# A change to a kernel

A Trainium2 kernel in raw Bass. Each change is traced through the code before it is run; then its result is given, and at the end why.

## The inputs

From the reference program:

~~~python
kernel_name = 'mk_gnn_resnorm_d2_gnn_r8_408538'
_drawn_inputs = setup_inputs
def setup_inputs(seed: int=0):
    np.random.seed(seed)
    _w = jnp.asarray
    def _rec_inputs():
        import jax
        import jax.numpy as jnp
        _gk = jax.random.key(seed)
        x = -0.000202 + 1 * jax.random.normal(jax.random.fold_in(_gk, 1), (12500, 128), jnp.float32)
        src = jax.random.randint(jax.random.fold_in(_gk, 2), (200000,), 0, 12500, jnp.int32)
        dst = jnp.minimum((12500 * jax.random.uniform(jax.random.fold_in(_gk, 3), (200000,)) ** 2.0).astype(jnp.int32), 99999)
        _o = jnp.argsort(dst, stable=True)
        src = src[_o]
        dst = dst[_o]
        return (x, src, dst)
    x, src, dst = _rec_inputs()
    def _L0_gnn_setup():
        import jax, jax.numpy as jnp
        import numpy as np
        N_NODES = 6250
        N_EDGES = 100000
        D = 128
        L = 3
        key = jax.random.key(seed)
        ks = jax.random.split(key, 8)
        h = jax.random.normal(ks[0], (N_NODES, D), dtype=jnp.float32)
        src = jax.random.randint(ks[1], (N_EDGES,), 0, N_NODES, dtype=jnp.int32)
        dst = jax.random.randint(ks[2], (N_EDGES,), 0, N_NODES, dtype=jnp.int32)
        w_scale = 0.05
        W1 = jax.random.normal(ks[3], (L, D, D), dtype=jnp.float32) * w_scale
        b1 = jnp.zeros((L, D), dtype=jnp.float32)
        W2 = jax.random.normal(ks[4], (L, D, D), dtype=jnp.float32) * w_scale
        b2 = jnp.zeros((L, D), dtype=jnp.float32)
        eps = jnp.zeros((L,), dtype=jnp.float32)
        return {'h': h, 'src': src, 'dst': dst, 'W1': W1, 'b1': b1, 'W2': W2, 'b2': b2, 'eps': eps}
    _L0_gnn_all = _L0_gnn_setup()
    _L0_gnn_in = {k: v for k, v in _L0_gnn_all.items() if k in ('W1', 'b1', 'W2', 'b2', 'eps')}
    del _L0_gnn_all
    def _L1_gnn_setup():
        import jax, jax.numpy as jnp
        import numpy as np
        N_NODES = 2500
        N_EDGES = 80000
        CHANNEL = 128
        LEAKY_ALPHA = 0.2
        key = jax.random.key(seed)
        k_h, k_w, k_a, k_s, k_d = jax.random.split(key, 5)
        C = CHANNEL
        h = jax.random.normal(k_h, (N_NODES, C), dtype=jnp.float32)
        w = jax.random.normal(k_w, (2 * C, C), dtype=jnp.float32) * np.sqrt(2.0 / (3 * C))
        a = jax.random.normal(k_a, (C, 1), dtype=jnp.float32) * np.sqrt(2.0 / (C + 1))
        src = jax.random.randint(k_s, (N_EDGES,), 0, N_NODES, dtype=jnp.int32)
        dst = jax.random.randint(k_d, (N_EDGES,), 0, N_NODES, dtype=jnp.int32)
        return {'h': h, 'w': w, 'a': a, 'src': src, 'dst': dst}
    _L1_gnn_all = _L1_gnn_setup()
    _L1_gnn_in = {k: v for k, v in _L1_gnn_all.items() if k in ('w', 'a')}
    del _L1_gnn_all
    return {'x': x, 'src': src, 'dst': dst, 'L0_gnn_W1': _L0_gnn_in['W1'], 'L0_gnn_b1': _L0_gnn_in['b1'], 'L0_gnn_W2': _L0_gnn_in['W2'], 'L0_gnn_b2': _L0_gnn_in['b2'], 'L0_gnn_eps': _L0_gnn_in['eps'], 'L1_gnn_w': _L1_gnn_in['w'], 'L1_gnn_a': _L1_gnn_in['a']}
def setup_inputs(seed=0):
    import zlib
    import numpy as np
    out = dict(_drawn_inputs(seed))
    spreads = {'L0_gnn_b1': (0.0, 0.1), 'L0_gnn_b2': (0.0, 0.1), 'L0_gnn_eps': (0.0, 2.0)}
    factors = {'L1_gnn_w': 4.339, 'L1_gnn_a': 4.181}
    for name, (base, spread) in spreads.items():
        noise = np.random.default_rng([zlib.crc32(name.encode()), seed]).standard_normal(out[name].shape)
        drawn = base * np.exp(spread * noise) if base else spread * noise
        out[name] = jnp.asarray(drawn.astype(out[name].dtype))
    for name, factor in factors.items():
        out[name] = (out[name] * factor).astype(out[name].dtype)
    return out
~~~

## The kernel

This version passes the check below. Parts that the changes do not touch are left out, as marked.

~~~python
from contextlib import ExitStack
import numpy as np
import concourse.bass as bass
from concourse import mybir
from concourse.alu_op_type import AluOpType as ALU
f32 = mybir.dt.float32
bf16 = mybir.dt.bfloat16
i32 = mybir.dt.int32
i16 = mybir.dt.int16
ACT = mybir.ActivationFunctionType
AX = mybir.AxisListType.X
PE_E, DVE_E, SP_E = mybir.EngineType.PE, mybir.EngineType.DVE, mybir.EngineType.SP
P = 128
D = 128
N = 12500
E = 200000
LAYERS = 3
C = 4
W = C * P
CHUNKS = -(-N // P)
NPAD = CHUNKS * P
BLOCKS = -(-CHUNKS // C)
LAST = BLOCKS - 1
C_LAST = CHUNKS - LAST * C
N_LAST = N - (CHUNKS - 1) * P
WINS = CHUNKS
ROWS = -(-E // P)
TPI = 16
HALF = TPI // 2
T = -(-(ROWS + WINS - 1) // TPI) * TPI
TURNS = T // TPI
GROUPS = T // HALF
RG = -(-T // P)
QROWS = RG * P
QPAD = QROWS * P
QUAD = 4
QUADS = TPI // QUAD
PAIRS = TPI // 2
BANKS = 4
PW = D + 1
ROW = PW + D
NEG_SLOPE = 0.2
LN_EPS = 1e-5
EP = 125
EC = E // EP
PP, PC = 112, 116
HI = CHUNKS
LAYER_A, LAYER_B = LAYERS, LAYERS + 1
LOOKED = (0, 1, 2, 3, 4, 5, 6, 7)
HOT_POOL = (1, 3, 5, 7)
HOT_ACT = (0, 2, 4, 6)
LOOKS = len(LOOKED)
LO_HOTS = 2
AHEAD = 8
LAP = AHEAD * HALF
LAPS = T // LAP
# ... lines 57 to 59 left out
    def __init__(self, eng, sem):
        self.eng, self.sem, self.base, self.k, self.outer = eng, sem, 0, 0, []
    def add(self, ins):
        ins.then_inc(self.sem, 1)
        self.k += 1
    def wait(self):
        self.eng.wait_ge(self.sem, self.base + self.k)
    def enter(self, turn, per_turn):
        self.outer.append((self.base, self.k, per_turn))
        self.base, self.k = self.base + self.k + turn * per_turn, 0
    def leave(self, turns):
        base, k, per_turn = self.outer.pop()
        assert self.k == per_turn, f"a turn adds {self.k}, not {per_turn}"
        self.base, self.k = base, k + turns * per_turn
def gnn(nc, x, src, dst, w1, b1, w2, b2, eps, w, a, out):
    ctx = ExitStack()
    with ctx:
        def sb(name, shape, dt):
            return ctx.enter_context(nc.sbuf_tensor(name, shape, dt))
        def sem(name):
            return ctx.enter_context(nc.semaphore(name))
        def sems(name, n):
            return [sem(f"{name}{i}") for i in range(n)]
        ds = bass.ds
        edge_src = nc.dram_tensor("edge_src", (QROWS, P), i32).ap()
        edge_dst = nc.dram_tensor("edge_dst", (QROWS, P), i32).ap()
        rel_rows = nc.dram_tensor("rel_rows", (QROWS, P), i16).ap()
        lo_rows = nc.dram_tensor("lo_rows", (QROWS, P), i16).ap()
        tile_info = nc.dram_tensor("tile_info", (RG, P), i32).ap()
        table_g = nc.dram_tensor("table_g", (NPAD, D), f32).ap()
        table_p = nc.dram_tensor("table_p", (NPAD, ROW), f32).ap()
        x1_of = nc.dram_tensor("x1_of", (QROWS, P, D), f32).ap()
# ... lines 92 to 94 left out
        def per_tile(at, dt=f32):
            return big[:, at:at + QROWS].bitcast(dt).rearrange("p (r e) -> p r e", r=RG)
        def per_tile16(at):
            return big[:, at:at + QROWS // 2].bitcast(i16).rearrange("p (r e) -> p r e", r=RG)
# ... lines 99 to 114 left out
        iota_i = big[:, pad_at + 2 * PC:pad_at + 2 * PC + P].bitcast(i32)
# ... lines 116 to 144 left out
        hot = sb("hot", [P, HALF, P], f32)
# ... lines 146 to 159 left out
        den_hot = work[:, 8 * W:8 * W + 8 * 2 * P].rearrange("p (s h n) -> p s h n", s=8, h=2)
# ... lines 161 to 168 left out
        iota_f = sb("iota_f", [P, P], f32)
# ... lines 170 to 177 left out
        def piece(n):
            taken[0] += n
            assert taken[0] <= 13 * W + 3 * C * ROW
            return work[:, taken[0] - n:taken[0]]
        ones = piece(P)
        before = piece(P)
# ... lines 184 to 214 left out
        b21 = sb("b21", [P, 2, D], f32)
        b2_last = sb("b2_last", [P, D], f32)
        w_pq = sb("w_pq", [P, 2 * PW], f32)
        a_08 = sb("a_08", [P, PW], f32)
        eps1 = sb("eps1", [P, LAYERS], f32)
        score = sb("score", [P, TPI], f32)
        inside = sb("inside", [P, TPI], f32)
        rel_turn = sb("rel_turn", [P, TPI], f32)
        outside = sb("outside", [P, TPI], f32)
        masked_s = sb("masked_s", [P, TPI], f32)
        exp_now = sb("exp_now", [P, TPI], f32)
        hilo_i = sb("hilo_i", [P, 2, TPI], i32)
        hilo = sb("hilo", [P, 2, TPI], f32)
        psum = ctx.enter_context(nc.psum_tensor("psum", [P, 8, W], f32))
        ps = [psum[:, i, :] for i in range(8)]
        den_ps = ps[4][:, 0:HI]
        const_in = sem("const_in")
        zeroed = sem("zeroed")
        nodes_in = sem("nodes_in")
        weights_in = sem("weights_in")
# ... lines 235 to 273 left out
        hot_ready = sem("hot_ready")
        rows_used = sem("rows_used")
        bank_free = sem("bank_free")
        added = sems("added", HALF)
# ... lines 278 to 299 left out
        pos_ready = sem("pos_ready")
        score_ready = sem("score_ready")
        masked = sem("masked")
        exp_ready = sem("exp_ready")
        exp_kept = sem("exp_kept")
        den_hot_ready = sem("den_hot_ready")
        den_added = sem("den_added")
# ... lines 307 to 309 left out
        lo_hot_ready = sem("lo_hot_ready")
# ... lines 311 to 323 left out
        CONSTS = 10
        WEIGHTS = 10
        DEN_AFTER_PAIR = {3: 0, 4: 1, 5: 2, 6: 3}
        DEN_AFTER_QUAD = {0: (0, 1), 1: (2, 3)}
        USED = TPI
        def stand_alone(eng):
            eng.sem_inc(passed, 1)
        def load_windows(first, engine, n=HALF):
            _, values = nc.values_load_multi_w_load_instructions(
                tile_win[0:1, ds(first, n)], engines=(engine,), min_val=0, max_val=WINS - 1,
                skip_runtime_bounds_check_because="a tile's window, by its making")
            return list(values)
        def n_chunks(b):
            return C_LAST if b == LAST else C
        def agg_chunk(c):
            return agg[:, c * D:(c + 1) * D]
        def agg_block(b):
            return agg[:, b * W:b * W + n_chunks(b) * D]
        def by_chunk(ap, n):
            return ap.rearrange("p (c d) -> p c d", c=n)
        def x_rows(ap, b):
            if b != LAST:
                return [(slice(0, P), slice(0, C), ap[b * W:(b + 1) * W, :].rearrange("(c p) d -> p c d", p=P))]
            n0 = LAST * W
            n1 = n0 + (C_LAST - 1) * P
            return [(slice(0, P), slice(0, C_LAST - 1), ap[n0:n1, :].rearrange("(c p) d -> p c d", p=P)),
                    (slice(0, N_LAST), slice(C_LAST - 1, C_LAST), ap[n1:N, :].rearrange("(c p) d -> p c d", c=1))]
        def table_block(table, b):
            n = n_chunks(b)
            return table[b * W:b * W + n * P, :].rearrange("(c p) f -> p c f", p=P)
        def uses(b, k):
            return b // k
        def x_parts(b):
            return 2 if b == LAST else 1
        def gathers(no, turn):
            return 16 * (no * TURNS + turn + 1)
        def laps(no, lap):
            return 16 * (no * LAPS + lap + 1)
        def flip(eng, bank, rows_in, n):
            for c in range(n):
                ins = eng.transpose(bank[:, c * P:(c + 1) * P], rows_in(c), ident[:, :])
            return ins
# ... lines 366 to 390 left out
            def stage(lane, group):
                sp.dma_start(idx_now[:, lane * HALF:(lane + 1) * HALF], src_t[:, ds(group * HALF, HALF)]).then_inc(staged[lane], 16)
            def stage_first():
                for lane in range(AHEAD):
                    stage(lane, lane)
            def stage_ahead(no):
                with sp.Fori(0, LAPS - 1) as i:
                    for lane in range(AHEAD):
                        sp.wait_ge(rows_used, USED + no * T + i * LAP + (lane + 1) * HALF)
                        stage(lane, (i + 1) * AHEAD + lane)
                for lane in range(AHEAD):
                    sp.wait_ge(rows_used, USED + no * T + (LAPS - 1) * LAP + (lane + 1) * HALF)
                    stage(lane, lane)
            def keep_half(turn, h):
                for q in range(2 * h, 2 * h + 2):
                    for j in range(q * QUAD, (q + 1) * QUAD):
                        sp.wait_ge(row_in[j], gathers(LAYER_A, turn))
                    sp.dma_start(x1_of[ds(turn * TPI + q * QUAD, QUAD), :, :].rearrange("r e d -> e r d"),
                                 slots[:, q * QUAD:(q + 1) * QUAD, PW:ROW]).then_inc(kept[h], 16)
            def release(group_turn, h):
                sp.wait_ge(kept[h], 32 * (group_turn + 1))
                stand_alone(sp)
                sp.wait_ge(rows_used, USED + LAYER_A * T + group_turn * TPI + (h + 1) * HALF)
                sp.sem_inc(free, 1)
# ... lines 415 to 427 left out
            def store_g(stage_no, b):
                s = b % 2
                sp.wait_ge(g_rows_done, stage_no * BLOCKS + b + 1)
                sp.dma_start(table_block(table_g, b), g_rows[:, s, 0:n_chunks(b), :]).then_inc(table_out[s], 16)
            def load_x(b):
                for p, c, rows_of_x in x_rows(x, b):
                    sp.dma_start(x_in[p, b % 3, c, :], rows_of_x).then_inc(x_loaded[b % 3], 16)
# ... lines 435 to 461 left out
            def load_quad(q, turn):
                sp.dma_start(slots[:, q * QUAD:(q + 1) * QUAD, 0:D],
                             x1_of[ds(turn * TPI + q * QUAD, QUAD), :, :].rearrange("r e d -> e r d")).then_inc(x1_in[q], 16)
# ... lines 465 to 507 left out
            def gather_edges(table, to, landed):
                for r in range(RG):
                    pool.indirect_dma_start(out=to[:, r, :], out_offset=None, in_=table,
                                            in_offset=bass.IndirectOffsetOnAxis(ap=row_i[:, r:r + 1], axis=0)) \
                        .then_inc(landed, 16)
# ... lines 513 to 515 left out
            def gather(lane, j, table, wide):
                slot = (lane * HALF + j) % TPI
                at = lane * HALF + j
                pool.indirect_dma_start(out=slots[:, slot, 0:wide], out_offset=None, in_=table,
                                        in_offset=bass.IndirectOffsetOnAxis(ap=idx_now[:, at:at + 1], axis=0)) \
                    .then_inc(row_in[slot], 16)
            def gather_rows(no, table, wide):
                with pool.Fori(0, LAPS) as i:
                    for lane in range(AHEAD):
                        pool.wait_ge(staged[lane], laps(no, i))
                        if no == LAYER_A:
                            pool.wait_ge(free, i * AHEAD + lane + 1)
                            stand_alone(pool)
                        for j in range(HALF):
                            if no != LAYER_A and j % QUAD == 0:
                                pool.wait_ge(rows_used, USED - TPI + no * T + i * LAP + lane * HALF + j + QUAD)
                                stand_alone(pool)
                            gather(lane, j, table, wide)
# ... lines 534 to 554 left out
            def weigh_half(turn, h):
                pool.wait_ge(weight_ready, 2 * turn + h + 1)
                for j in HOT_POOL:
                    t = h * HALF + j
                    pool.wait_ge(rows_used, USED - HALF + LAYER_B * T + turn * TPI + t + 1)
                    stand_alone(pool)
                    pool.tensor_scalar(hot[:, j, :], iota_f[:, :], rel_now[:, t:t + 1], weight[:, t:t + 1],
                                       ALU.is_equal, ALU.mult).then_inc(hot_pool, 1)
# ... lines 563 to 566 left out
        def _(act):
# ... lines 568 to 572 left out
            def row_of(of, l):
                return of[l, :].rearrange("(o d) -> o d", o=1).to_broadcast([P, D])
            act.dma_start(w1_s[:, :], w1[0, :, :]).then_inc(weights_in, 16)
            act.dma_start(w2_s[:, :], w2[LAYERS - 1, :, :]).then_inc(weights_in, 16)
            act.dma_start(b1_s[:, :], b1[0, :].rearrange("(p o) -> p o", o=1)).then_inc(weights_in, 16)
            act.dma_start(b2_last[:, :], row_of(b2, LAYERS - 1)).then_inc(weights_in, 16)
            act.dma_start(w1_next, w1[1:LAYERS, :, :].rearrange("l f d -> f l d")).then_inc(weights_in, 16)
            act.dma_start(w2_first, w2[0:LAYERS - 1, :, :].rearrange("l f d -> f l d")).then_inc(weights_in, 16)
            for l in range(LAYERS - 1):
                act.dma_start(b1_wide[:, l, :], row_of(b1, l + 1)).then_inc(weights_in, 16)
                act.dma_start(b2_col[:, l:l + 1], b2[l, :].rearrange("(p o) -> p o", o=1)).then_inc(weights_in, 16)
            X_PARTS, PART = 4, -(-(CHUNKS - 1) // 4)
# ... lines 585 to 590 left out
            for l in range(LAYERS - 1):
                act.activation(w2_flat[:, l, :], ps[5][:, l * P:(l + 1) * P], ACT.Copy).then_inc(w2_taken, 1)
            act.wait_ge(ones_set, 2)
            act.wait_ge(nodes_in, 16 * (X_PARTS + 1))
            for k in range(X_PARTS):
                c0, c1 = k * PART, CHUNKS if k == X_PARTS - 1 else (k + 1) * PART
                act.activation(agg[:, c0 * D:c1 * D], agg[:, c0 * D:c1 * D], ACT.Copy, scale=eps1[:, 0:1]).then_inc(agg_scaled, 1)
            act.wait_ge(w21_done, LAYERS - 1)
            for l in range(LAYERS - 1):
                act.activation(w21[:, l, :], ps[6][:, l * D:(l + 1) * D], ACT.Copy)
                act.activation(b21[:, l, :], ps[7][:, l * D:(l + 1) * D], ACT.Copy).then_inc(w21_taken, 1)
            def take_z(k):
                act.wait_ge(z_flipped, k + 1)
                if k >= 2:
                    act.wait_ge(up_done, k - 1)
                n = n_chunks(k)
                act.activation(z_t[:, k % 2, 0:n * P], ps[k % 2][:, 0:n * P], ACT.Copy).then_inc(z_taken, 1)
            def relu(stage_no, k, bank, ready, bias):
                act.wait_ge(ready, stage_no * BLOCKS + k + 1)
                if k >= 2:
                    act.wait_ge(down_done, stage_no * BLOCKS + k - 1)
                n = n_chunks(k)
                if bias:
                    ins = act.activation(hid[:, k % 2, 0:n * P], bank[:, 0:n * P], ACT.Relu, bias=b1_s[:, :])
                else:
                    ins = act.activation(hid[:, k % 2, 0:n * P], bank[:, 0:n * P], ACT.Relu)
                ins.then_inc(hid_done, 1)
            def deviation(m, s, n):
                act.wait_ge(var_ready, m + 1)
                act.activation(std[:, s, 0:n], mean_var[:, s, 0:n, 1], ACT.Sqrt, bias=ln_eps[:, :]).then_inc(std_ready, 1)
# ... lines 621 to 627 left out
            for k in range(BLOCKS + 2):
                if k < BLOCKS:
                    relu(2, k, ps[0], z_flipped, False)
                if k >= 2:
# ... lines 632 to 634 left out
                    if b >= 2:
                        act.wait_ge(pq_done, b - 1)
                    act.activation(x1_t[:, b % 2, 0:n * P], ps[2][:, 0:n * P], ACT.Copy).then_inc(x1_taken, 1)
                if k < BLOCKS:
                    deviation(k, k % 3, n_chunks(k))
                if k >= 2:
                    act.wait_ge(pq_done, b + 1)
                    act.activation(p_rows[:, b % 3, 0:n, 0:PW], psum[:, 4:4 + n, 0:PW], ACT.Copy).then_inc(p_taken, 1)
            act.sem_inc(pos_ready, BANKS)
            def load_rel(h, turn):
                act.dma_start(rel_row[:, h, :], rel_rows[ds(turn * TPI + h * HALF, HALF), :]
                              .rearrange("(o g) e -> o (g e)", o=1).to_broadcast([P, HALF * P])).then_inc(rel_in[h], 16)
            def exponentials(i):
                act.wait_ge(masked, i + 1)
                act.activation(exp_now[:, :], masked_s[:, :], ACT.Exp).then_inc(exp_ready, 1)
                act.wait_ge(exp_ready, i + 1)
                act.activation(exp_both[:, 1, ds(i * TPI, TPI)], exp_now[:, :], ACT.Copy, scale=-1.0)
                act.activation(exp_t[:, ds(i * TPI, TPI)], exp_now[:, :], ACT.Copy).then_inc(exp_kept, 1)
            def score_turn(i, last):
                exponentials(i)
                for j in range(PAIRS):
                    if not last and j % (PAIRS // 2) == 1:
                        h = j // (PAIRS // 2)
                        act.wait_ge(hot_t_ready, i * QUADS + 2 * h + 2)
                        load_rel(h, i + 1)
                    if j % 2 == 0:
                        act.wait_ge(score_ready, i * QUADS + j // 2 + 1)
                    act.wait_ge(rows_used, USED + LAYER_A * T + i * TPI + 2 * j + 2)
                    of = by_chunk(ps[j % BANKS][:, 0:2 * PW], 2)
                    act.activation(pos[:, j % BANKS, :, 0:D], of[:, :, 0:D], ACT.Relu)
                    act.activation(pos[:, j % BANKS, :, D:PW], of[:, :, D:PW], ACT.Copy).then_inc(pos_ready, 1)
            act.wait_ge(rel_out, 16)
            for h in range(2):
# ... lines 668 to 673 left out
            act.wait_ge(rows_used, USED + LAYER_B * T)
            def load_lo(s, group):
                act.dma_start(lo_row[:, s, 0:LOOKS * P], lo_rows[ds(group * HALF, LOOKS), :]
                              .rearrange("(o g) e -> o (g e)", o=1).to_broadcast([P, LOOKS * P])).then_inc(lo_in[s], 16)
            def prepare(turn, h, more):
                group = 2 * turn + h
                if more:
                    act.wait_ge(lo_hot_ready, LO_HOTS * (group + 1))
                    load_lo(h, group + 2)
                act.wait_ge(weight_ready, group + 1)
                def distance(n):
                    t = h * HALF + HOT_ACT[n]
                    act.wait_ge(hot_act, len(HOT_ACT) * (group + 2) + max(n - 1, 0))
                    act.activation(away[:, n % 2, :], iota_f[:, :], ACT.Abs, bias=rel_neg[:, t:t + 1]).then_inc(away_ready, 1)
                def weigh(n):
                    j = HOT_ACT[n]
                    t = h * HALF + j
                    act.wait_ge(away_ready, len(HOT_ACT) * group + n + 1)
                    act.wait_ge(rows_used, USED - HALF + LAYER_B * T + turn * TPI + t + 1)
                    act.activation(hot[:, j, :], away[:, n % 2, :], ACT.Relu, bias=weight[:, t:t + 1],
                                   scale=weight_neg[:, t:t + 1]).then_inc(hot_act, 1)
                for n in range(len(HOT_ACT)):
                    distance(n)
                    if n >= 1:
                        weigh(n - 1)
                weigh(len(HOT_ACT) - 1)
            act.sem_inc(hot_act, 2 * len(HOT_ACT))
            act.sem_inc(hot_pool, 2 * len(HOT_POOL))
            for s in range(2):
                load_lo(s, s)
            with act.Fori(0, TURNS - 1) as i:
                for h in range(2):
                    prepare(i, h, True)
            for h in range(2):
                prepare(TURNS - 1, h, False)
            for k in range(BLOCKS + 1):
                if k < BLOCKS:
# ... lines 711 to 722 left out
        def _(pe):
# ... lines 724 to 727 left out
            pe.wait_ge(down_ready, 1)
            pe.matmul(ps[1][:, 0:1], ones[0:EP, :], steps_down[0:EP, :], start=True, stop=True).then_inc(down_summed, 1)
            pe.wait_ge(order_known, 1)
            with pe.If(pe.value_load(unordered[0:1, 0:1], min_val=0, max_val=E) > 0):
                pe.wait_ge(starts_ready, 1)
                pe.matmul(ps[0][0:EP, 0:WINS], ones[0:EP, 0:EP], place[0:EP, :], start=True, stop=True).then_inc(starts_summed, 1)
                with pe.Fori(0, EC) as t:
                    pe.wait_ge(edge_hot_ready, t + 1)
# ... lines 736 to 748 left out
            for l in range(LAYERS - 1):
                pe.wait_ge(w2_taken, l + 1)
                pe.matmul(ps[6][:, l * D:(l + 1) * D], w2_flat[:, l, :], w1_next[:, l, :], start=True, stop=True)
                pe.matmul(ps[7][:, l * D:(l + 1) * D], b2_wide[:, l, :], w1_next[:, l, :], start=True,
                          stop=True).then_inc(w21_done, 1)
            def flip_edges(no, of):
                for q in range(QUADS):
                    m = no * QUADS + q
                    if m >= BANKS:
                        pe.wait_ge(g_taken, m - BANKS + 1)
                    for r in range(4 * q, min(4 * q + 4, RG)):
                        ins = pe.transpose(ps[m % BANKS][:, (r - 4 * q) * P:(r - 4 * q + 1) * P], of[:, r, :], ident[:, :])
                    ins.then_inc(g_flipped, 1)
# ... lines 762 to 765 left out
            pe.wait_ge(g_taken, 2 * QUADS)
            def row_of(t, wide):
                return slots[:, t, 0:wide]
            def sum_tiles(no):
                with pe.Fori(0, TURNS) as i:
                    for t in range(TPI):
                        q = (t % HALF) // QUAD
                        if t % QUAD == 0:
                            pe.wait_ge(added[q * QUAD + QUAD - 1], no * GROUPS + 2 * i + t // HALF + 1)
                            pe.wait_ge(hot_ready, no * 2 * GROUPS + i * QUADS + t // QUAD + 1)
                        pe.wait_ge(row_in[t], gathers(no, i))
                        ins = pe.matmul(ps[t % HALF][:, 0:D], hot[:, t % HALF, :], row_of(t, D), start=True, stop=True)
                        if t % QUAD == QUAD - 1:
                            ins.then_inc(rows_used, QUAD)
                pe.wait_ge(added[HALF - 1], (no + 1) * GROUPS + 1)
            def flip_z(stage_no, k, bank):
                n = n_chunks(k)
                flip(pe, bank, lambda c: agg_chunk(k * C + c), n).then_inc(z_flipped, 1)
            def down(stage_no, k, bank, weight):
                n = n_chunks(k)
                pe.wait_ge(hid_done, stage_no * BLOCKS + k + 1)
                for c in range(n):
                    ins = pe.matmul(bank[:, c * D:(c + 1) * D], hid[:, k % 2, c * P:(c + 1) * P], weight, start=True, stop=True)
                ins.then_inc(down_done, 1)
            sum_tiles(0)
            pe.wait_ge(w21_taken, LAYERS - 1)
            for k in range(BLOCKS + 2):
# ... lines 793 to 796 left out
                if 1 <= k <= BLOCKS:
# ... lines 798 to 801 left out
                    n = n_chunks(b)
                    pe.matmul(ps[2 + b % 2][:, 0:n * P], w1_s[:, :], z_t[:, b % 2, 0:n * P], start=True, stop=True).then_inc(up_done, 1)
                if k >= 2:
                    b = k - 2
# ... lines 806 to 822 left out
            for k in range(BLOCKS + 2):
# ... lines 824 to 827 left out
                if k >= 2:
# ... lines 829 to 831 left out
                    if b >= 1:
                        pe.wait_ge(x1_taken, b)
                    flip(pe, ps[2], lambda c: p_rows[:, b % 3, c, PW:ROW], n).then_inc(x1_flipped, 1)
                if k < BLOCKS:
                    if k >= 2:
# ... lines 837 to 850 left out
            def add_den(i, q):
                pe.wait_ge(den_hot_ready, i * QUADS + q + 1)
                for t in range(q * QUAD, (q + 1) * QUAD):
                    ins = pe.matmul(den_ps, den_hot[:, t % 8, 1, :], den_hot[:, t % 8, 0, 0:HI], start=False, stop=False)
                ins.then_inc(den_added, QUAD)
# ... lines 856 to 874 left out
            for q in range(QUADS):
                add_den(TURNS, q)
            pe.matmul(den_ps, zeros[:, :], zeros[:, 0:HI], start=False, stop=True).then_inc(den_added, 1)
            def look_up(s, group):
                pe.wait_ge(lo_hot_ready, 2 * (group + 1))
                for j in LOOKED:
                    to = ps[4 + 2 * s + j // QUAD][:, (j % QUAD) * HI:(j % QUAD + 1) * HI]
                    for k in range(3):
                        ins = pe.matmul(to, lo_hot[:, s, j * P:(j + 1) * P], rden_3[:, k, :], start=(k == 0), stop=(k == 2))
                ins.then_inc(looked_up, 1)
            def sum_half(turn, h):
                group = 2 * turn + h
                for j in range(HALF):
# ... lines 888 to 896 left out
                    pe.matmul(ps[j // 2][:, (j % 2) * D:(j % 2 + 1) * D], hot[:, j, :], row_of(h * HALF + j, D),
                              start=True, stop=True).then_inc(rows_used, 1)
            pe.wait_ge(rden_ready, 1)
            look_up(0, 0)
# ... lines 901 to 909 left out
        def _(dve):
# ... lines 911 to 923 left out
            dve.memset(ones[:, :], 1.0).then_inc(ones_set, 1)
            dve.wait_ge(consts, CONSTS)
            dve.tensor_copy(iota_f[:, :], iota_i)
            dve.tensor_copy(node_c[:, :], node_i[:, :])
            dve.tensor_copy(tile_c[:, :], tile_i[:, :])
            own.add(dve.tensor_copy(first_f[:, :], first_i[:, :]))
            own.wait()
# ... lines 931 to 979 left out
            dve.memset(a_08[:, D:PW], 1.0)
            dve.tensor_scalar(eps1[:, :], eps1[:, :], 1.0, None, ALU.add).then_inc(ones_set, 1)
            dve.wait_ge(weights_in, 16 * WEIGHTS)
            for l in range(LAYERS - 1):
# ... lines 984 to 1007 left out
            dve.tensor_copy(info_t, ps[4][:, 0:P]).then_inc(info_taken, 1)
            def take_edges(no, to):
                for q in range(QUADS):
                    m = no * QUADS + q
                    wide = min(4 * P, QROWS - 4 * P * q)
                    dve.wait_ge(g_flipped, m + 1)
                    dve.tensor_copy(to[:, 4 * P * q:4 * P * q + wide], ps[m % BANKS][:, 0:wide]).then_inc(g_taken, 1)
            dve.wait_ge(src_in, 16 * RG)
            dve.tensor_copy(g_srcf, g_src).then_inc(g_ready, 1)
# ... lines 1017 to 1028 left out
            def hot_quad(group, q):
                first = group * HALF + q * QUAD
                dve.tensor_tensor(hot[:, q * QUAD:(q + 1) * QUAD, :],
                                  iota_f[:, :].rearrange("p (o n) -> p o n", o=1).to_broadcast([P, QUAD, P]),
                                  rel_t[:, ds(first, QUAD)].rearrange("p (t o) -> p t o", o=1).to_broadcast([P, QUAD, P]),
                                  ALU.is_equal).then_inc(hot_ready, 1)
            def sums_of(window):
                to = agg[:, ds(window * D, D)]
                dve.lower_ap(to)
                return to
            def add_tile(t, window, sums, summed):
                to = sums_of(window)
                if summed:
                    dve.wait_ge(rows_used, USED + LAYER_B * T + t + summed)
                dve.wait_ge(bank_free, HALF + t)
                dve.tensor_tensor(to, to, sums, ALU.add).then_inc(bank_free, 1)
            def add_quad(l, group, q, windows):
                for j in range(q * QUAD, (q + 1) * QUAD):
                    to = sums_of(windows[j])
                    if j % QUAD == 0:
                        dve.wait_ge(rows_used, USED + l * T + group * HALF + (q + 1) * QUAD)
                    if j:
                        dve.wait_ge(added[j - 1], l * GROUPS + group + 2)
                    else:
                        dve.wait_ge(added[HALF - 1], l * GROUPS + group + 1)
                    dve.tensor_tensor(to, to, ps[j][:, 0:D], ALU.add).then_inc(added[j], 1)
            def layer_sums(l):
                dve.wait_ge(rows_used, USED + l * T)
                for q in range(2):
                    hot_quad(0, q)
                def sum_turn(turn, last):
                    windows = load_windows(turn * TPI, DVE_E, TPI)
                    for h in range(2):
                        for q in range(2):
                            add_quad(l, 2 * turn + h, q, windows[h * HALF:(h + 1) * HALF])
                            if not (last and h):
                                hot_quad(2 * turn + h + 1, q)
                with dve.Fori(0, TURNS - 1) as i:
                    sum_turn(i, False)
                sum_turn(TURNS - 1, True)
            def table_rows(stage_no):
                for b in range(BLOCKS):
                    s, n = b % 2, n_chunks(b)
                    dve.wait_ge(down_done, stage_no * BLOCKS + b + 1)
                    before_b = len(range(s, b, 2)) + stage_no * len(range(s, BLOCKS, 2))
                    if before_b:
                        dve.wait_ge(table_out[s], 16 * before_b)
                    dve.tensor_tensor(g_rows[:, s, 0:n, :], by_chunk(ps[4 + s][:, 0:n * D], n),
                                      b21[:, stage_no, :].rearrange("p (o d) -> p o d", o=1).to_broadcast([P, n, D]),
                                      ALU.add).then_inc(g_rows_done, 1)
                    dve.wait_ge(g_rows_done, stage_no * BLOCKS + b + 1)
                    dve.scalar_tensor_tensor(by_chunk(agg_block(b), n), g_rows[:, s, 0:n, :], eps1[:, stage_no + 1:stage_no + 2],
                                             b1_wide[:, stage_no, :].rearrange("p (o d) -> p o d", o=1).to_broadcast([P, n, D]),
                                             ALU.mult, ALU.add).then_inc(agg_set, 1)
                dve.wait_ge(agg_set, (stage_no + 1) * BLOCKS)
            dve.wait_ge(w21_taken, LAYERS - 1)
            layer_sums(0)
            table_rows(0)
            layer_sums(1)
            table_rows(1)
            layer_sums(2)
            def moments(ready, value, of, k, n):
                dve.wait_ge(ready, value)
                for c in range(n):
                    ins = dve.bn_stats(stats[:, k % 2, c, :], of(c))
                own.add(ins)
                own.wait()
                for c in range(n):
                    ins = dve.bn_aggr(mean_var[:, k % 3, c, :], stats[:, k % 2, c, :])
                ins.then_inc(var_ready, 1)
            def inverse(m, s, n):
                dve.wait_ge(var_ready, m + 1)
                dve.wait_ge(std_ready, m + 1)
                own.add(dve.reciprocal(rstd[:, s, 0:n], std[:, s, 0:n]))
                own.wait()
            dve.wait_ge(rel_out, 16)
            dve.wait_ge(lo_out, 16)
            for k in range(BLOCKS + 2):
# ... lines 1107 to 1121 left out
                if k >= 2:
# ... lines 1123 to 1126 left out
                    dve.tensor_copy(q_rows[:, b * C * PW:(b * C + n) * PW].rearrange("p (c f) -> p c f", c=n),
                                    psum[:, 4:4 + n, PW:2 * PW]).then_inc(q_taken, 1)
            def wide(col, n):
                return col.rearrange("p (t o) -> p t o", o=1).to_broadcast([P, QUAD, n])
            def iotas(n):
                return iota_f[:, 0:n].rearrange("p (o n) -> p o n", o=1).to_broadcast([P, QUAD, n])
            def den_quad(i, q):
                here = slice(q * QUAD, (q + 1) * QUAD)
                at = slice((q % 2) * QUAD, (q % 2 + 1) * QUAD)
                dve.wait_ge(den_added, i * TPI + (q + 1) * QUAD)
                own.add(dve.tensor_tensor(den_hot[:, at, 0, 0:HI], iotas(HI), wide(hilo[:, 0, here], HI), ALU.is_equal))
                dve.tensor_tensor(den_hot[:, at, 1, :], iotas(P), wide(hilo[:, 1, here], P), ALU.is_equal)
                own.wait()
                dve.tensor_tensor(den_hot[:, at, 0, 0:HI], den_hot[:, at, 0, 0:HI], wide(exp_now[:, here], HI),
                                  ALU.mult).then_inc(den_hot_ready, 1)
            def scores(i, k):
                dve.wait_ge(pos_ready, BANKS + i * PAIRS + 2 * k + 2)
                at = slice((k % 2) * 2, (k % 2) * 2 + 2)
                of = pos[:, at, :, :].rearrange("p s k d -> p (s k) d")
                own.add(dve.tensor_tensor(of, of, a_08[:, :].rearrange("p (o d) -> p o d", o=1).to_broadcast([P, QUAD, PW]), ALU.mult))
                own.wait()
                dve.tensor_reduce(score[:, k * QUAD:(k + 1) * QUAD], of, axis=AX, op=ALU.add).then_inc(score_ready, 1)
            def mask_scores(i):
                dve.wait_ge(score_ready, 2 + i * QUADS)
                own.add(dve.tensor_tensor(score[:, :], score[:, :], inside[:, :], ALU.mult))
                own.wait()
                dve.tensor_tensor(masked_s[:, :], score[:, :], outside[:, :], ALU.add).then_inc(masked, 1)
            def hot_pairs(i, d):
                if d % 2 == 0:
                    dve.wait_ge(rel_in[d // 2], 16 * (i + 1))
                dve.wait_ge(rows_used, USED + LAYER_A * T + (i - 1) * TPI + QUAD * (d + 1))
                dve.tensor_scalar(hot_t[:, d, :], rel_row[:, d // 2, (d % 2) * QUAD * P:(d % 2 + 1) * QUAD * P],
                                  node_c[:, 0:1], None, ALU.is_equal).then_inc(hot_t_ready, 1)
            def score_turn(i, last):
                mask_scores(i)
                hot_pairs(i, 2)
                hot_pairs(i, 3)
                for k in range(QUADS):
                    scores(i, k)
                    if k == 0:
                        dve.wait_ge(exp_ready, i + 1)
                    for q in DEN_AFTER_QUAD.get(k, ()):
                        den_quad(i, q)
                    if k == QUADS // 2:
                        dve.tensor_single_scalar(hilo_i[:, 0, :], src_t[:, ds(i * TPI, TPI)], 7, ALU.logical_shift_right)
                        own.add(dve.tensor_single_scalar(hilo_i[:, 1, :], src_t[:, ds(i * TPI, TPI)], P - 1, ALU.bitwise_and))
                        own.add(dve.tensor_copy(rel_turn[:, :], rel_t[:, ds(i * TPI, TPI)]))
                        own.wait()
                        dve.tensor_copy(hilo[:, :, :], hilo_i[:, :, :])
                        own.add(dve.tensor_scalar(inside[:, :], rel_turn[:, :], 0.0, None, ALU.is_ge))
                        own.wait()
                        own.add(dve.scalar_tensor_tensor(inside[:, :], rel_turn[:, :], float(P), inside[:, :], ALU.is_lt, ALU.mult))
                        own.wait()
                        own.add(dve.tensor_scalar(outside[:, :], inside[:, :], 1e30, -1e30, ALU.mult, ALU.add))
                    if k >= QUADS // 2 and not last:
                        hot_pairs(i + 1, k - QUADS // 2)
            dve.wait_ge(q_taken, BLOCKS)
            dve.wait_ge(x1_kept, BLOCKS)
            hot_pairs(0, 0)
            hot_pairs(0, 1)
            with dve.Fori(0, TURNS - 1) as i:
                own.enter(i, 14)
# ... lines 1189 to 1191 left out
            mask_scores(TURNS)
            dve.wait_ge(exp_ready, TURNS + 1)
            for q in range(QUADS):
                den_quad(TURNS, q)
# ... lines 1196 to 1213 left out
            own.wait()
            dve.wait_ge(hi_ready, 1)
            dve.wait_ge(exp_kept, TURNS + 1)
            def hot_lo(s, group, lap):
                dve.wait_ge(lo_in[s], 16 * (lap + 1))
                for e0, e1 in ((0, QUAD * P), (QUAD * P, LOOKS * P)):
                    dve.tensor_scalar(lo_hot[:, s, e0:e1], lo_row[:, s, e0:e1], node_c[:, 0:1], None,
                                      ALU.is_equal).then_inc(lo_hot_ready, 1)
            def weights_of(s, group, lap, more):
                here = slice(s * HALF, (s + 1) * HALF)
                dve.wait_ge(hot_act, len(HOT_ACT) * (group + 1))
                dve.wait_ge(hot_pool, len(HOT_POOL) * (group + 1))
                dve.tensor_copy(rel_2[:, :, here], rel_both[:, :, ds(group * HALF, HALF)])
                dve.wait_ge(looked_up, group + 1)
                for j in LOOKED:
                    of = ps[4 + 2 * s + j // QUAD][:, (j % QUAD) * HI:(j % QUAD + 1) * HI]
                    ins = dve.scalar_tensor_tensor(chosen[:, j, :], iota_f[:, 0:HI], hi_t[:, ds(group * HALF + j, 1)], of,
                                                   ALU.is_equal, ALU.mult, accum_out=rden_e[:, s * HALF + j:s * HALF + j + 1])
                own.add(ins)
                given = exp_both[:, :, ds(TPI + group * HALF, HALF)]
                dve.lower_ap(given)
                own.wait()
                dve.tensor_tensor(weight_2[:, :, here], rden_e[:, here].rearrange("p (o t) -> p o t", o=1).to_broadcast([P, 2, HALF]),
                                  given, ALU.mult).then_inc(weight_ready, 1)
            def add_half(turn, h, windows):
                group = 2 * turn + h
                for j in range(HALF):
                    add_tile(group * HALF + j, windows[h * HALF + j], ps[j // 2][:, (j % 2) * D:(j % 2 + 1) * D],
                             0 if j % QUAD else QUAD)
            def turn_windows(turn):
                return load_windows(turn * TPI, DVE_E, TPI)
            hot_lo(0, 0, 0)
            hot_lo(1, 1, 0)
            weights_of(0, 0, 0, True)
            hot_lo(0, 2, 1)
            with dve.Fori(0, TURNS - 2) as i:
                own.enter(i, 2)
                for h in range(2):
                    weights_of(1 - h, 2 * i + h + 1, i + h, True)
                    hot_lo(1 - h, 2 * i + h + 3, i + 1 + h)
                    if h == 0:
                        windows = turn_windows(i)
                    add_half(i, h, windows)
                own.leave(TURNS - 2)
            weights_of(1, GROUPS - 3, TURNS - 2, True)
            hot_lo(1, GROUPS - 1, TURNS - 1)
            windows = turn_windows(TURNS - 2)
            add_half(TURNS - 2, 0, windows)
            weights_of(0, GROUPS - 2, TURNS - 1, False)
            add_half(TURNS - 2, 1, windows)
            weights_of(1, GROUPS - 1, TURNS - 1, False)
            windows = turn_windows(TURNS - 1)
            add_half(TURNS - 1, 0, windows)
            add_half(TURNS - 1, 1, windows)
            dve.wait_ge(bank_free, HALF + T)
            for k in range(BLOCKS + 1):
                if k < BLOCKS:
# ... lines 1271 to 1273 left out
                if k >= 1:
# ... lines 1275 to 1277 left out
                    dve.scalar_tensor_tensor(shift[:, s, 0:n], mean_var[:, s, 0:n, 0], -1.0, rstd[:, s, 0:n],
                                             ALU.mult, ALU.mult).then_inc(shift_ready, 1)
_INS = ["x", "src", "dst", "L0_gnn_W1", "L0_gnn_b1", "L0_gnn_W2", "L0_gnn_b2", "L0_gnn_eps", "L1_gnn_w", "L1_gnn_a"]
def kernel(**inputs):
    import concourse.bacc as bacc
    from concourse.bass_utils import run_bass_kernel_spmd
    nc = bacc.Bacc("TRN2", target_bir_lowering=False, num_devices=1)
    arrays, args = {}, []
    for name in _INS:
        given = np.ascontiguousarray(inputs[name])
        arrays[f"in_{name}"] = given
        args.append(nc.dram_tensor(f"in_{name}", given.shape, mybir.dt.from_np(given.dtype), kind="ExternalInput").ap())
    out = nc.dram_tensor("out", (N, D), f32, kind="ExternalOutput").ap()
    gnn(nc, *args, out)
    return run_bass_kernel_spmd(nc, [arrays], core_ids=[0]).results[0]["out"]
~~~

## The check

Each version is built for the chip and then run in the instruction-level simulator with its race detector on. The run must end, and the outputs must be finite and agree with the reference within bounds. A version can fail by a data race, a semaphore race, a deadlock, NaN or inf, wrong values, a read of memory that it has not written, or a refusal by the build. The simulator fills memory that was never written with NaN and refuses most reads of bytes that still belong to an earlier tile.

## Change 1, to the kernel above

~~~diff
--- before.py
+++ after.py
@@ -228,6 +228,9 @@
         psum = ctx.enter_context(nc.psum_tensor("psum", [P, 8, W], f32))
         ps = [psum[:, i, :] for i in range(8)]
         den_ps = ps[4][:, 0:HI]
+        iota_ps = ps[7][:, 0:P]
+        a_ps = ps[6][:, 0:PW]
+        exp_ps = ps[5][:, 0:TPI]
         const_in = sem("const_in")
         zeroed = sem("zeroed")
         nodes_in = sem("nodes_in")
@@ -300,6 +303,7 @@
         pos_ready = sem("pos_ready")
         score_ready = sem("score_ready")
         masked = sem("masked")
+        exp_made = sem("exp_made")
         exp_ready = sem("exp_ready")
         exp_kept = sem("exp_kept")
         den_hot_ready = sem("den_hot_ready")
@@ -646,8 +650,9 @@
                               .rearrange("(o g) e -> o (g e)", o=1).to_broadcast([P, HALF * P])).then_inc(rel_in[h], 16)
             def exponentials(i):
                 act.wait_ge(masked, i + 1)
-                act.activation(exp_now[:, :], masked_s[:, :], ACT.Exp).then_inc(exp_ready, 1)
-                act.wait_ge(exp_ready, i + 1)
+                act.activation(exp_now[:, :], masked_s[:, :], ACT.Exp).then_inc(exp_made, 1)
+                act.wait_ge(exp_made, i + 1)
+                act.activation(exp_ps, exp_now[:, :], ACT.Copy).then_inc(exp_ready, 1)
                 act.activation(exp_both[:, 1, ds(i * TPI, TPI)], exp_now[:, :], ACT.Copy, scale=-1.0)
                 act.activation(exp_t[:, ds(i * TPI, TPI)], exp_now[:, :], ACT.Copy).then_inc(exp_kept, 1)
             def score_turn(i, last):
@@ -677,9 +682,6 @@
                               .rearrange("(o g) e -> o (g e)", o=1).to_broadcast([P, LOOKS * P])).then_inc(lo_in[s], 16)
             def prepare(turn, h, more):
                 group = 2 * turn + h
-                if more:
-                    act.wait_ge(lo_hot_ready, LO_HOTS * (group + 1))
-                    load_lo(h, group + 2)
                 act.wait_ge(weight_ready, group + 1)
                 def distance(n):
                     t = h * HALF + HOT_ACT[n]
@@ -696,14 +698,22 @@
                     distance(n)
                     if n >= 1:
                         weigh(n - 1)
+                    if more and n == 2:
+                        act.wait_ge(lo_hot_ready, LO_HOTS * (group + 3))
+                        load_lo(h, group + 4)
                 weigh(len(HOT_ACT) - 1)
             act.sem_inc(hot_act, 2 * len(HOT_ACT))
             act.sem_inc(hot_pool, 2 * len(HOT_POOL))
             for s in range(2):
                 load_lo(s, s)
-            with act.Fori(0, TURNS - 1) as i:
+            for s in range(2):
+                act.wait_ge(lo_hot_ready, LO_HOTS * (s + 1))
+                load_lo(s, s + 2)
+            with act.Fori(0, TURNS - 2) as i:
                 for h in range(2):
                     prepare(i, h, True)
+            for h in range(2):
+                prepare(TURNS - 2, h, False)
             for h in range(2):
                 prepare(TURNS - 1, h, False)
             for k in range(BLOCKS + 1):
@@ -774,7 +784,7 @@
                             pe.wait_ge(added[q * QUAD + QUAD - 1], no * GROUPS + 2 * i + t // HALF + 1)
                             pe.wait_ge(hot_ready, no * 2 * GROUPS + i * QUADS + t // QUAD + 1)
                         pe.wait_ge(row_in[t], gathers(no, i))
-                        ins = pe.matmul(ps[t % HALF][:, 0:D], hot[:, t % HALF, :], row_of(t, D), start=True, stop=True)
+                        ins = pe.matmul(ps[q][:, (t % QUAD) * D:(t % QUAD + 1) * D], hot[:, t % HALF, :], row_of(t, D), start=True, stop=True)
                         if t % QUAD == QUAD - 1:
                             ins.then_inc(rows_used, QUAD)
                 pe.wait_ge(added[HALF - 1], (no + 1) * GROUPS + 1)
@@ -1029,7 +1039,7 @@
             def hot_quad(group, q):
                 first = group * HALF + q * QUAD
                 dve.tensor_tensor(hot[:, q * QUAD:(q + 1) * QUAD, :],
-                                  iota_f[:, :].rearrange("p (o n) -> p o n", o=1).to_broadcast([P, QUAD, P]),
+                                  iota_ps.rearrange("p (o n) -> p o n", o=1).to_broadcast([P, QUAD, P]),
                                   rel_t[:, ds(first, QUAD)].rearrange("p (t o) -> p t o", o=1).to_broadcast([P, QUAD, P]),
                                   ALU.is_equal).then_inc(hot_ready, 1)
             def sums_of(window):
@@ -1051,7 +1061,7 @@
                         dve.wait_ge(added[j - 1], l * GROUPS + group + 2)
                     else:
                         dve.wait_ge(added[HALF - 1], l * GROUPS + group + 1)
-                    dve.tensor_tensor(to, to, ps[j][:, 0:D], ALU.add).then_inc(added[j], 1)
+                    dve.tensor_tensor(to, to, ps[q][:, (j % QUAD) * D:(j % QUAD + 1) * D], ALU.add).then_inc(added[j], 1)
             def layer_sums(l):
                 dve.wait_ge(rows_used, USED + l * T)
                 for q in range(2):
@@ -1082,6 +1092,8 @@
                                              ALU.mult, ALU.add).then_inc(agg_set, 1)
                 dve.wait_ge(agg_set, (stage_no + 1) * BLOCKS)
             dve.wait_ge(w21_taken, LAYERS - 1)
+            own.add(dve.tensor_copy(iota_ps, iota_f[:, :]))
+            own.wait()
             layer_sums(0)
             table_rows(0)
             layer_sums(1)
@@ -1129,7 +1141,7 @@
             def wide(col, n):
                 return col.rearrange("p (t o) -> p t o", o=1).to_broadcast([P, QUAD, n])
             def iotas(n):
-                return iota_f[:, 0:n].rearrange("p (o n) -> p o n", o=1).to_broadcast([P, QUAD, n])
+                return iota_ps[:, 0:n].rearrange("p (o n) -> p o n", o=1).to_broadcast([P, QUAD, n])
             def den_quad(i, q):
                 here = slice(q * QUAD, (q + 1) * QUAD)
                 at = slice((q % 2) * QUAD, (q % 2 + 1) * QUAD)
@@ -1137,13 +1149,13 @@
                 own.add(dve.tensor_tensor(den_hot[:, at, 0, 0:HI], iotas(HI), wide(hilo[:, 0, here], HI), ALU.is_equal))
                 dve.tensor_tensor(den_hot[:, at, 1, :], iotas(P), wide(hilo[:, 1, here], P), ALU.is_equal)
                 own.wait()
-                dve.tensor_tensor(den_hot[:, at, 0, 0:HI], den_hot[:, at, 0, 0:HI], wide(exp_now[:, here], HI),
+                dve.tensor_tensor(den_hot[:, at, 0, 0:HI], den_hot[:, at, 0, 0:HI], wide(exp_ps[:, here], HI),
                                   ALU.mult).then_inc(den_hot_ready, 1)
             def scores(i, k):
                 dve.wait_ge(pos_ready, BANKS + i * PAIRS + 2 * k + 2)
                 at = slice((k % 2) * 2, (k % 2) * 2 + 2)
                 of = pos[:, at, :, :].rearrange("p s k d -> p (s k) d")
-                own.add(dve.tensor_tensor(of, of, a_08[:, :].rearrange("p (o d) -> p o d", o=1).to_broadcast([P, QUAD, PW]), ALU.mult))
+                own.add(dve.tensor_tensor(of, of, a_ps.rearrange("p (o d) -> p o d", o=1).to_broadcast([P, QUAD, PW]), ALU.mult))
                 own.wait()
                 dve.tensor_reduce(score[:, k * QUAD:(k + 1) * QUAD], of, axis=AX, op=ALU.add).then_inc(score_ready, 1)
             def mask_scores(i):
@@ -1182,6 +1194,9 @@
                         hot_pairs(i + 1, k - QUADS // 2)
             dve.wait_ge(q_taken, BLOCKS)
             dve.wait_ge(x1_kept, BLOCKS)
+            own.add(dve.tensor_copy(iota_ps, iota_f[:, :]))
+            own.add(dve.tensor_copy(a_ps, a_08[:, :]))
+            own.wait()
             hot_pairs(0, 0)
             hot_pairs(0, 1)
             with dve.Fori(0, TURNS - 1) as i:
@@ -1214,11 +1229,16 @@
             own.wait()
             dve.wait_ge(hi_ready, 1)
             dve.wait_ge(exp_kept, TURNS + 1)
-            def hot_lo(s, group, lap):
+            def hot_lo(s, group, lap, added_next=None):
                 dve.wait_ge(lo_in[s], 16 * (lap + 1))
-                for e0, e1 in ((0, QUAD * P), (QUAD * P, LOOKS * P)):
+                windows = []
+                for q in range(LO_HOTS):
+                    e0, e1 = q * QUAD * P, (q + 1) * QUAD * P
                     dve.tensor_scalar(lo_hot[:, s, e0:e1], lo_row[:, s, e0:e1], node_c[:, 0:1], None,
                                       ALU.is_equal).then_inc(lo_hot_ready, 1)
+                    if added_next is not None:
+                        windows += load_windows(added_next * HALF + q * QUAD, DVE_E, QUAD)
+                return windows
             def weights_of(s, group, lap, more):
                 here = slice(s * HALF, (s + 1) * HALF)
                 dve.wait_ge(hot_act, len(HOT_ACT) * (group + 1))
@@ -1238,10 +1258,8 @@
             def add_half(turn, h, windows):
                 group = 2 * turn + h
                 for j in range(HALF):
-                    add_tile(group * HALF + j, windows[h * HALF + j], ps[j // 2][:, (j % 2) * D:(j % 2 + 1) * D],
+                    add_tile(group * HALF + j, windows[j], ps[j // 2][:, (j % 2) * D:(j % 2 + 1) * D],
                              0 if j % QUAD else QUAD)
-            def turn_windows(turn):
-                return load_windows(turn * TPI, DVE_E, TPI)
             hot_lo(0, 0, 0)
             hot_lo(1, 1, 0)
             weights_of(0, 0, 0, True)
@@ -1250,21 +1268,17 @@
                 own.enter(i, 2)
                 for h in range(2):
                     weights_of(1 - h, 2 * i + h + 1, i + h, True)
-                    hot_lo(1 - h, 2 * i + h + 3, i + 1 + h)
-                    if h == 0:
-                        windows = turn_windows(i)
+                    windows = hot_lo(1 - h, 2 * i + h + 3, i + 1 + h, 2 * i + h)
                     add_half(i, h, windows)
                 own.leave(TURNS - 2)
             weights_of(1, GROUPS - 3, TURNS - 2, True)
-            hot_lo(1, GROUPS - 1, TURNS - 1)
-            windows = turn_windows(TURNS - 2)
+            windows = hot_lo(1, GROUPS - 1, TURNS - 1, GROUPS - 4)
             add_half(TURNS - 2, 0, windows)
             weights_of(0, GROUPS - 2, TURNS - 1, False)
-            add_half(TURNS - 2, 1, windows)
+            add_half(TURNS - 2, 1, load_windows((GROUPS - 3) * HALF, DVE_E))
             weights_of(1, GROUPS - 1, TURNS - 1, False)
-            windows = turn_windows(TURNS - 1)
-            add_half(TURNS - 1, 0, windows)
-            add_half(TURNS - 1, 1, windows)
+            for h in range(2):
+                add_half(TURNS - 1, h, load_windows((GROUPS - 2 + h) * HALF, DVE_E))
             dve.wait_ge(bank_free, HALF + T)
             for k in range(BLOCKS + 1):
                 if k < BLOCKS:
~~~

### Trace

1. Hunks in order.
 - New names: `iota_ps` (bank 7, 128 columns), `a_ps` (bank 6, 129 columns), `exp_ps` (bank 5, 16 columns).
 - New semaphore `exp_made`.
 - `exponentials`: Exp counts `exp_made`; a Copy to `exp_ps` counts `exp_ready`.
 - `prepare`: `load_lo` moves after `weigh(1)`, for group+4; two more loads precede the loop; the loop is a turn shorter.
 - `sum_tiles` and `add_quad`: tile t moves from bank t%8 to bank q, column block t%4.
 - `hot_quad`, `iotas`, `den_quad`, `scores`: one input moves to PSUM.
 - DVE copies iota into bank 7 before `layer_sums(0)`; iota and `a_08` into banks 7 and 6 before scoring.
 - `hot_lo` also loads window registers, four after each of its two operations; `add_half` indexes `windows[j]`.

2. Operand legality. VectorE takes at most one tensor input from PSUM, as the Trainium skill's PSUM page states. `hot_quad`: `iota_ps` with `rel_t` (SBUF). `den_quad`: `iotas` with `hilo`; `den_hot` with `exp_ps`. `scores`: `pos` with `a_ps`. One each. The new PSUM writes are f32, 4 bytes wide, by ScalarE and VectorE, and each view lies inside a 512-column bank. Legal.

3. Banks 0 and 1 in the layer sums. Does PE write a bank that DVE still reads? For group 0, PE at t=0 waits `added[3] >= 1`, at t=4 `added[7] >= 1`. In `add_quad`, j=1 of group 0 waits `added[0] >= 2`, so the count carries a seed of 1 (the seeding line is not printed). At i=0, t=8 (group 1, q=0) PE waits `added[3] >= 2`, so tile 3 of group 0 is added, and j=1..3 each waited for their predecessor. In the other direction, DVE at j=0 waits `rows_used >= 16 + 4` and at j=4 `>= 16 + 8`, counts that the last matmul of each quad posts; matmuls complete in program order. A middle trip, i=50, t=12: PE waits `added[7] >= 102`, which is groups 0 to 100 added plus the seed; it writes group 101. Last, i=103: group 207 needs 208. While DVE reads bank 0, PE can be only in bank 1. Ordered.

4. Four matmuls with `start=True` share a bank. Each clears the bank's written bits, not its data; each tile is one matmul, so none later accumulates. Columns 0:128 to 384:512 are disjoint, and `add_quad` uses the same index. Values hold.

5. First life of `iota_ps`. Bank 7 last held `b21` products; ACT reads both and posts `w21_taken`. DVE waits `w21_taken >= 2` before the copy, then `own.wait()`. `iota_f` was written long before. What overwrites bank 7 between layers? Printed lines put flips of stage 0 in banks 0 and 1, up in 2 and 3, and `table_rows` reads 4 and 5. Stage 1's flip lines are left out; no printed line writes bank 7 there. Is a new layer's write of bank 0 safe from ACT's relu reads? PE waits for `hot_ready` of the new layer, posted after `table_rows`, which waited `down_done` for all blocks, and down waits `hid_done`. Safe.

6. Second life. The P/Q products use `psum[:, 4:4+n]`, so block 23 overwrites banks 6 and 7. CHUNKS=98, BLOCKS=25, C_LAST=2: block 24 touches only 4 and 5. DVE waits `q_taken >= 25` and then copies; no printed DVE line waits on `p_taken`. Could ACT still read bank 6 or 7 for block 23? Block 24's copy into `q_rows` follows PE's block 24 products, which go over banks 4 and 5 that ACT reads for block 23. PE's guard there is in left-out lines; it must wait for `p_taken` 24 for its own reuse of banks 4 and 5, and ACT's block 23 read is one instruction over all four banks. Nothing printed opens this.
 The earlier reads of bank 7 by `hot_quad` precede the products, since PE waited for their `hot_ready`.

7. `exp_ps`. ACT writes bank 5 after `masked >= i+1`, incremented by DVE after all its `q_rows` reads. Block 24's ACT read is earlier on ACT; the same `masked` wait covers it only if DVE has waited for `p_taken` by then, which left-out lines must show. Could ACT overwrite turn i's values while `den_quad(i,3)` reads them? `den_quad(i,2)` and `(i,3)` run after `scores(i,1)`; `scores(i,2)` then has an `own.wait()` on a later instruction, and VectorE is FIFO and drains each operation before the next starts. `mask_scores(i+1)` comes after that. Ordered. DVE reads only after `exp_ready >= i+1`, now posted by the PSUM copy; ACT waits `exp_made` between Exp and the copies. The other two copies read `exp_now`, already complete. Last: `exp_ready >= 105` for i=104 posts from `exponentials(TURNS)`; its ACT call is in left-out lines but uses the same function.

8. Banks 5 to 7 during scoring. ACT reads scores from `ps[j % BANKS]`, banks 0 to 3; denominators use bank 4. `look_up` overwrites 4 to 7 only after PE's `rden_ready`, behind the denominator's last products and so behind `den_hot_ready` of the last `den_quad`. No overlap in printed lines.

9. `own` counts. New adds lie outside loops, and `enter` starts from base+k. A scoring turn still adds 1 mask + 4 scores + 4 den + 5 = 14; the last loop still adds 2.

10. `load_lo`. Loads 0 and 1, then `lo_hot_ready >= 2` → 2, `>= 4` → 3. In `prepare(0,0)`: `>= 6` → group 4; `prepare(0,1)`: `>= 8` → 5. A middle one, g=100: `>= 206` → 104. Final i=101, h=1: g=203, `>= 412` → 207=GROUPS-1. Every group is loaded once. Slot h is reloaded only after `hot_lo(g+2)` finished its two operations, which waited that slot's previous DMA, so one DMA is in flight per `lo_in` and the waits `16*(lap+1)` cannot be met early.

11. Does the moved wait deadlock? DVE runs `weights_of(g)`, `hot_lo(g+2)`, `add(g-1)`. ACT in `prepare(g)` waits for `hot_lo(g+2)`; that needs the load issued in `prepare(g-2)`, or the starting loads. `weights_of(g)` needs `hot_act >= 4(g+1)`, with 8 seeded: prepare up to g-2. Before the wait, `weigh(1)` needs PE's use of group g-1, which needs bank reuse after `add(g-2)`, earlier on DVE than `weights_of(g)`. `sum_half` is partly left out, but no ACT load enters it. The starting waits need only `hot_lo(0)` and `hot_lo(1)`, fed by loads 0 and 1. No cycle.

12. The removed wait `2*(group+1)` guarded only the load. `prepare` still waits `weight_ready >= group+1` before reading `rel_neg` and `weight_neg`.

13. Windows. i=0, h=0 loads tiles 0..3 and 4..7 and adds group 0; h=1 loads group 1. Tail: `GROUPS - 4` = 204 for turn 102 half 0, 205 for half 1, then 206 and 207. Fewer registers live at once (8, not 16). All `turn_windows` calls are gone. The `hot_lo` ranges remain 0:512 and 512:1024.

14. Weighing. The riskiest new access is DVE's write of banks 6 and 7 before scoring; `dve.wait_ge(q_taken, BLOCKS)` closes it through PE's reuse of banks 4 and 5. Unseen stage 1 bank choices are the remaining exposure. No fault found; the forecast is a pass.

Verdict before the run: it passes the check (chance of passing: 88 in 100).

### Result

The version passed the check. It also gave the right result on a Trainium2 chip.

## Why change 1 passed

A near version failed with a data race:

~~~text
PsumBankConflict: PSUM bank conflict (core 0): DVE READ(psum) and the earlier PE WRITE(psum) both use PSUM bank 7, partitions 0-31, and nothing orders them: the earlier instruction is PE instruction #55 and engine DVE is only synchronized with PE instructions through #51.
Prior Instruction I-3783 :  PE Matmult out=[dt.float32@psum_set+3584:[[4096, 128], [1, 128]]] in=[dt.float32@rows_set+1799:[[4112, 128], [1, 128]], dt.float32@hot_set+896:[[1024, 128], [1, 128]]] start_tensor_calc=True stop_tensor_calc=True tile_size=(128, 128) tile_position=(0, 0)  update:S[rows_used]+=4
[cut]
~~~

From that version to this one (the hunks that bear on the fault; 9 others are left out):

~~~diff
--- before.py
+++ after.py
@@ -227,7 +229,7 @@
         ps = [psum[:, i, :] for i in range(8)]
         den_ps = ps[4][:, 0:HI]
-        iota_ps = ps[7][:, W - P:W]
-        a_08 = ps[6][:, W - PW:W]
-        exp_now = ps[5][:, W - TPI:W]
+        iota_ps = ps[7][:, 0:P]
+        a_ps = ps[6][:, 0:PW]
+        exp_ps = ps[5][:, 0:TPI]
         const_in = sem("const_in")
         zeroed = sem("zeroed")
@@ -781,5 +785,5 @@
                             pe.wait_ge(hot_ready, no * 2 * GROUPS + i * QUADS + t // QUAD + 1)
                         pe.wait_ge(row_in[t], gathers(no, i))
-                        ins = pe.matmul(ps[t % HALF][:, 0:D], hot[:, t % HALF, :], row_of(t, D), start=True, stop=True)
+                        ins = pe.matmul(ps[q][:, (t % QUAD) * D:(t % QUAD + 1) * D], hot[:, t % HALF, :], row_of(t, D), start=True, stop=True)
                         if t % QUAD == QUAD - 1:
                             ins.then_inc(rows_used, QUAD)
@@ -1059,5 +1062,5 @@
                     else:
                         dve.wait_ge(added[HALF - 1], l * GROUPS + group + 1)
-                    dve.tensor_tensor(to, to, ps[j][:, 0:D], ALU.add).then_inc(added[j], 1)
+                    dve.tensor_tensor(to, to, ps[q][:, (j % QUAD) * D:(j % QUAD + 1) * D], ALU.add).then_inc(added[j], 1)
             def layer_sums(l):
                 dve.wait_ge(rows_used, USED + l * T)
~~~

The easiest break is bank 7. `hot_quad` now reads `iota_ps = ps[7][:, 0:P]` throughout the layer sums, while PE runs ahead of DVE by a quad.

In the near version PE wrote `ps[t % HALF][:, 0:D]`. The message's write at `psum_set+3584` is 7*512, the start of bank 7; `hot_set+896` is 7*128 and `rows_set+1799` is 7*257, so it is the matmul of tile 7. DVE was synchronized through PE #51 while #55 was tile 7's matmul, four later. That fits `add_quad` for q=0 having waited for tile 3 only; the DVE read is likely the `hot_quad` that follows, since the message does not name its instruction. The near view, `ps[7][:, W - P:W]`, used other columns, which did not help: the message rejects a shared bank, and the Trainium skill's PSUM page says disjoint columns of one bank and quadrant still collide.

Here `ps[q][:, (t % QUAD) * D:(t % QUAD + 1) * D]` keeps the sums in banks 0 and 1, and `add_quad` reads the same blocks. Bank 7 is left to the iota. PE's `added` wait and DVE's `rows_used` wait order banks 0 and 1 quad by quad.

The trace in hindsight. The forecast was right. Step 3 did the deciding work: sums only in banks 0 and 1, with 102 and 208 recounted correctly. But no step joined this to `hot_quad` reading bank 7 during the sums; step 5 asked only what happens "between layers", and step 14 ranked a different access as riskiest.

Step 7 is false in "drains each operation before the next starts": the skill's VectorE page says a next op that is not held starts earlier. The queue is strict FIFO, and the pass shows the simulator found the `exp_ps` reuse ordered.

Steps 3 (the seed of `added`), 5 (stage 1's flip lines), 6 (the `p_taken` guard), 7 (a `p_taken` wait by DVE, the call of `exponentials(TURNS)`) and 11 (`sum_half`) rested on left-out lines. The simulator pass and the right chip result settle those doubts for this build.

To carry over. When a constant operand moves into a PSUM bank, list every engine's accesses to that whole bank, not just its columns, and check that a wait orders each pair, or move the other engine's accesses to another bank.
